# A change to a kernel

A Trainium2 kernel in raw Bass. Each change is traced through the code before it is run; then its result is given, and at the end why.

## The inputs

From the reference program:

~~~python
kernel_name = 'mk_gps_d2_gnn_r16_a771d1'
~~~

The reference program's inputs, by name, type and shape:

~~~text
x: float32 [625, 1024]
src: int32 [20000]
dst: int32 [20000]
edge_type_8: int32 [20000]
L0_gnn_weight: float32 [8, 1024, 1024]
L0_gnn_root: float32 [1024, 1024]
L0_gnn_bias: float32 [1024]
L0_gnn_w_gate: float32 [2048, 1024]
L0_gnn_b_gate: float32 [1024]
L0_mix_Wq: float32 [1024, 1024]
L0_mix_bq: float32 [1024]
L0_mix_Wk: float32 [1024, 1024]
L0_mix_bk: float32 [1024]
L0_mix_Wv: float32 [1024, 1024]
L0_mix_bv: float32 [1024]
L0_mix_Wo: float32 [1024, 1024]
L0_mix_bo: float32 [1024]
L0_ffn_q_nw: float32 [255, 1024]
L0_ffn_q_nb: float32 [255]
L0_ffn_q_w1: float32 [256, 1024, 16]
L0_ffn_q_b1: float32 [256, 16]
L0_ffn_q_w2: float32 [256, 16, 1024]
L0_ffn_q_b2: float32 [256, 1024]
L0_ffn_k_nw: float32 [255, 1024]
L0_ffn_k_nb: float32 [255]
L0_ffn_k_w1: float32 [256, 1024, 16]
L0_ffn_k_b1: float32 [256, 16]
L0_ffn_k_w2: float32 [256, 16, 1024]
L0_ffn_k_b2: float32 [256, 1024]
L0_ffn_v_nw: float32 [255, 1024]
L0_ffn_v_nb: float32 [255]
L0_ffn_v_w1: float32 [256, 1024, 16]
L0_ffn_v_b1: float32 [256, 16]
L0_ffn_v_w2: float32 [256, 16, 1024]
L0_ffn_v_b2: float32 [256, 1024]
L0_ffn_f_nw: float32 [255, 1024]
L0_ffn_f_nb: float32 [255]
L0_ffn_f_w1: float32 [256, 1024, 16]
L0_ffn_f_b1: float32 [256, 16]
L0_ffn_f_w2: float32 [256, 16, 1024]
L0_ffn_f_b2: float32 [256, 1024]
L1_gnn_W: float32 [1024, 1024]
L1_gnn_b: float32 [1024]
L1_mix_Wq: float32 [1024, 1024]
L1_mix_bq: float32 [1024]
L1_mix_Wk: float32 [1024, 1024]
L1_mix_bk: float32 [1024]
L1_mix_Wv: float32 [1024, 1024]
L1_mix_bv: float32 [1024]
L1_mix_Wo: float32 [1024, 1024]
L1_mix_bo: float32 [1024]
L1_ffn_index_b: int32 [128]
L1_ffn_index_t: int32 [128]
L1_ffn_sw1: float32 [512, 1024]
L1_ffn_sb1: float32 [512]
L1_ffn_sw2: float32 [512, 1024]
L1_ffn_sb2: float32 [512]
L1_ffn_sw3: float32 [1024, 512]
L1_ffn_sb3: float32 [1024]
L1_ffn_s_ln_g: float32 [512]
L1_ffn_s_ln_b: float32 [512]
L1_ffn_sg_w: float32 [1, 1024]
L1_ffn_sg_b: float32 [1]
L1_ffn_eg_w: float32 [8, 1024]
L1_ffn_eg_b: float32 [8]
L1_ffn_exp_bias: float32 [8]
L1_ffn_ew1: float32 [8, 512, 1024]
L1_ffn_eb1: float32 [8, 512]
L1_ffn_ew2: float32 [8, 512, 1024]
L1_ffn_eb2: float32 [8, 512]
L1_ffn_ew3: float32 [8, 1024, 512]
L1_ffn_eb3: float32 [8, 1024]
L1_ffn_sel_ln_g: float32 [512]
L1_ffn_sel_ln_b: float32 [512]
~~~

## The kernel

This version passes the check below. Parts that the changes do not touch are left out, as marked.

~~~python
from contextlib import ExitStack
import numpy as np
import concourse.bass as bass
from concourse import mybir
F32 = mybir.dt.float32
BF16 = mybir.dt.bfloat16
I32 = mybir.dt.int32
U32 = mybir.dt.uint32
ALU = mybir.AluOpType
ACT = mybir.ActivationFunctionType
AX_X = mybir.AxisListType.X
N = 625
T = 125
NT = N // T
HC = 313
NC2 = 2 * HC
D = 1024
P = 128
KC = D // P
R = 8
E_P = 125
HEAD = 64
LEAVES = 256
LEAF_W = 16
DEPTH = 8
GROUP_LEAVES = P // LEAF_W
GROUPS = LEAVES // GROUP_LEAVES
STEPS = GROUPS + NT - 1
UNROLL = 4
LOOPED = (STEPS - 1) // UNROLL * UNROLL
EXPERTS = 8
HID = 512
HK = HID // P
RING = 8
PAIRS = 4
EPS = 1e-5
COLS = {}
# ... lines 38 to 46 left out
NCOLS = _at
def route_jobs(f):
    return [(f"nodes_{f}", 2), (f"leaves_{f}", 2), (f"order_{f}", 4)]
def mix_jobs(layer):
    return [(f"q{layer}", 8), (f"k{layer}", 5), (f"v{layer}", 5), (f"kv{layer}", 8),
            (f"apply{layer}", 16), (f"o{layer}", 8)]
JOB = {}
# ... lines 54 to 64 left out
    JOB[_name] = _at
    _at += _n
ROUTE_STAGES = ("cnt", "pos", "cmp", "plan")
STAGES = (["ones", "xn0", "xn1", "norm1"] + [f"{k}_{f}" for f in "qkv" for k in ROUTE_STAGES]
          + ["post_q", "post_k", "y"] + [f"{k}_f" for k in ROUTE_STAGES] + ["post_f", "x_ffn0", "xn2", "adj", "xn3", "sh", "gather", "onehot"]
          + [f"z{e}" for e in range(EXPERTS)] + ["scatter"])
def stage(name):
    return STAGES.index(name) + 1
class Count:
    def __init__(self, n=0):
        self.n = n
        self.turn = 0
    def next(self, by=1):
        self.n += by
        return self.now()
    def now(self):
        return self.turn + self.n if not isinstance(self.turn, int) else self.n + self.turn
    def enter(self, i, per):
        self.turn = i * per
    def leave(self, turns_left, per):
        self.turn = 0
        self.n += turns_left * per
def gps_kernel(nc, xT, wts, tree_w, tree_b2, tree_tab, edges, cols, mix_rows, tree, ident_in, gate_cols, gate_rows, eb12, eb3,
# ... lines 88 to 90 left out
    with ctx:
        def sb(name, shape, dt=F32):
            return ctx.enter_context(nc.sbuf_tensor(name, shape, dt))
        def sem(name):
            return ctx.enter_context(nc.semaphore(name))
        x_dram = nc.dram_tensor("x_spill", (P, KC, NC2), F32).ap()
        in_dram = {f: nc.dram_tensor(f"sorted_in_{f}", (N, D), F32).ap() for f in "qkvf"}
        out_dram = {f: nc.dram_tensor(f"sorted_out_{f}", (N, D), F32).ap() for f in "qkvf"}
        counts_dram = nc.dram_tensor("relation_counts", (R, T, NT, NC2), F32).ap()
        big = sb("big", [P, 7, 5120])
        ring = [sb(f"ring{i}", [P, 1024]) for i in range(RING)]
        asum = sb("asum", [P, NT, NC2])
        tmp_a = sb("tmp_a", [P, 1024])
        tmp_b = sb("tmp_b", [P, 1024])
        mu = sb("mu", [P, NC2])
        rstd = sb("rstd", [P, NC2])
        ident = sb("ident", [P, P])
        ones = sb("ones", [P, P])
# ... lines 109 to 112 left out
        iota_n = sb("iota_n", [P, NC2])
        def feat(b):
            return big[:, b, 0:KC * NC2].rearrange("p (k n) -> p k n", k=KC)
        def tok(b):
            return big[0:T, b, :].rearrange("p (t d) -> p t d", t=NT)
        X, XN, B2, B3, B4, B5, B6 = (feat(i) for i in range(7))
        edge_f = big[0:E_P, 2, 0:3 * chunks].rearrange("p (a c) -> p a c", a=3)
        edge_i = big[0:E_P, 2, 1024:1024 + 3 * chunks].bitcast(I32).rearrange("p (a c) -> p a c", a=3)
        dst_f = edge_f[:, 1, :]
        key_f = edge_f[:, 2, :]
        iota_s = big[0:E_P, 3, 1024:1024 + 500].rearrange("p (r j) -> p r j", r=4)
        dst_hot = [big[0:E_P, 4, 1024 * u:1024 * u + HC].bitcast(BF16) for u in range(2)]
        src_hot = [big[0:E_P, 4, 2048 + 1024 * u:2048 + 1024 * u + 250].bitcast(BF16) for u in range(2)]
        counts_out = big[0:T, 5, 0:4 * NC2].rearrange("p (r n) -> p r n", r=4)
        rel = [big[0:T, 5 + u, 0:NT * NC2].rearrange("p (t n) -> p t n", t=NT) for u in range(2)]
        ps = [ctx.enter_context(nc.psum_tensor(f"pair{i}", [P, 1024], F32)) for i in range(PAIRS)]
        def halves(ap):
            return ap.rearrange("p (h c) -> p h c", h=2)
        def pair(j, rows=P):
            return halves(ps[j % PAIRS][0:rows, :])[:, :, 0:HC]
        piece_in = [sem(f"piece_in{i}") for i in range(RING)]
        pieces_used = sem("pieces_used")
        product_ready = sem("product_ready")
        psum_free = sem("psum_free")
        operands_ready = sem("operands_ready")
        squares_ready = sem("squares_ready")
        to_scalar = sem("to_scalar")
        from_scalar = sem("from_scalar")
        consts_in = sem("consts_in")
        x_in = sem("x_in")
        edges_in = sem("edges_in")
        iotas_ready = sem("iotas_ready")
        onehots_ready = sem("onehots_ready")
        onehots_used = sem("onehots_used")
        counts_taken = sem("counts_taken")
        staging_free = sem("staging_free")
        counts_stored = sem("counts_stored")
        rel_in = [sem(f"rel_in{u}") for u in range(2)]
        rel_used = sem("rel_used")
        rows_free = sem("rows_free")
        rows_in = sem("rows_in")
        out_ready = sem("out_ready")
# ... lines 155 to 225 left out
                     (gate_w.rearrange("p k n -> p (k n)"), gate_cols), (gate_b, gate_rows),
                     (eb_flat, eb12), (sel_gb, sel_rows), (eb3_sb, eb3)]
        block = ctx.enter_context(nc.Block())
        @block.sync
        def _(sp):
            sp.dma_start(edge_i, edges).then_inc(edges_in, 16)
            sp.dma_start(X, xT).then_inc(x_in, 16)
            for dst, src in ((ident[:], ident_in), (col[:], cols), (tree_sb[:], tree)):
                sp.dma_start(dst, src).then_inc(consts_in, 16)
            n = [0]
            def load_piece(src, turn=0):
                at = n[0]
                if at >= RING:
                    sp.wait_ge(pieces_used, turn * RING + (at + 1 - RING))
                sp.dma_start(ring[at % RING][:], src).then_inc(piece_in[at % RING], 16)
                n[0] += 1
            def load_run(first, count):
                if n[0] < RING:
                    for k in range(RING):
                        load_piece(wts[first + k])
                    first, count = first + RING, count - RING
                rounds = count // RING
                if rounds:
                    with sp.Fori(0, rounds) as i:
                        for k in range(RING):
                            load_piece(wts[bass.ds(i * RING + (first + k), 1)].rearrange(
                                "a p n -> (a p) n"), i)
                    n[0] += (rounds - 1) * RING
                for k in range(count % RING):
                    load_piece(wts[first + rounds * RING + k])
            def load_tree(fi):
                def load(step, which, turn=0):
                    g = sp.value_load(plan[0:1, fi, 0, bass.ds(step, 1)], min_val=0, max_val=GROUPS - 1)
                    load_piece(tree_w[bass.ds(g * 2 + (2 * GROUPS * fi + which), 1)].rearrange(
                        "a p n -> (a p) n"), turn)
                sp.wait_ge(operands_ready, stage(f"plan_{'qkvf'[fi]}"))
                load(0, 0)
                with sp.Fori(0, LOOPED // UNROLL) as i:
                    for u in range(UNROLL):
                        load(i * UNROLL + (u + 1), 0, i)
                        load(i * UNROLL + u, 1, i)
                n[0] += (LOOPED // UNROLL - 1) * 2 * UNROLL
                for step in range(LOOPED, STEPS):
                    if step + 1 < STEPS:
                        load(step + 1, 0)
                    load(step, 1)
            load_run(0, n_pieces["first"])
            for fi in range(3):
                load_tree(fi)
            load_run(n_pieces["first"], n_pieces["nodes_f"])
            load_tree(3)
            load_run(n_pieces["first"] + n_pieces["nodes_f"], n_pieces["last"])
            sp.wait_ge(out_ready, 1)
            sp.dma_start(out, X).then_inc(out_done, 16)
            sp.wait_ge(out_done, 16)
        @block.gpsimd
        def _(pool):
            pool.iota(iota_n[:], [[1, NC2]], base=0, channel_multiplier=0,
                      allow_small_or_imprecise_dtypes=True)
            pool.iota(token_id, [[T, NT]], base=0, channel_multiplier=1,
                      allow_small_or_imprecise_dtypes=True)
            pool.iota(leaf_less, [[1, EXPERTS]], base=-EXPERTS, channel_multiplier=0,
                      allow_small_or_imprecise_dtypes=True)
            pool.iota(iota_s, [[N, 4], [1, T]], base=0, channel_multiplier=0,
                      allow_small_or_imprecise_dtypes=True).then_inc(iotas_ready, 1)
            cd = counts_dram.rearrange("r p s n -> p r s n")
            pool.sem_inc(staging_free, 1)
            with pool.Fori(0, NT) as s:
                for q in range(2):
                    pool.wait_ge(counts_taken, s * 2 + (q + 2))
                    pool.dma_start(cd[:, 4 * q:4 * q + 4, bass.ds(s, 1), :].rearrange("p r s n -> p r (s n)"),
                                   counts_out).then_inc(counts_stored, 16)
                    pool.wait_ge(counts_stored, s * 32 + 16 * (q + 1))
                    pool.sem_inc(staging_free, 1)
            def bias_rows(layer):
                pool.wait_ge(rows_free, layer + 1)
                pool.dma_start(mix_rows_sb, mix_rows[layer:layer + 1, :]).then_inc(rows_in, 16)
            def scatter(f):
                fi = "qkvf".index(f)
                pool.wait_ge(operands_ready, stage(f"pos_{f}"))
                for t in range(NT):
                    pool.indirect_dma_start(
                        in_dram[f], bass.IndirectOffsetOnAxis(ap=rank_i[0:T, fi, t:t + 1].bitcast(U32), axis=0),
                        tok(2)[:, t, 0:D], None).then_inc(scattered, 16)
                pool.wait_ge(scattered, 16 * NT * (fi + 1))
            def load_sorted(f):
                pool.dma_start(tok(3)[:, :, 0:D], in_dram[f].rearrange("(t p) d -> p t d", p=T)
                               ).then_inc(sorted_in, 16)
            def rows_to_tokens(f):
                fi = "qkvf".index(f)
                pool.wait_ge(psum_free, JOB[f"steps_{f}"] + 2 * STEPS + PAIRS)
                pool.dma_start(out_dram[f].rearrange("(t p) d -> p t d", p=T), out_tok[f]
                               ).then_inc(out_stored, 16)
                pool.wait_ge(out_stored, 16 * (fi + 1))
                if f in "kv":
                    before = "turn_q" if f == "k" else "turn_k"
                    pool.wait_ge(psum_free, JOB[before] + 8 + PAIRS)
                for t in range(NT):
                    pool.indirect_dma_start(
# ... lines 325 to 328 left out
                    if at >= 2:
                        pool.wait_ge(b2_used, at - 1)
                    pool.indirect_dma_start(
                        (tmp_a, tmp_b)[at % 2][0:T, :], None, tree_b2[fi],
                        bass.IndirectOffsetOnAxis(ap=leaf_i[0:T, fi, t:t + 1].bitcast(U32), axis=0)
                    ).then_inc(b2_in[at % 2], 16)
            bias_rows(0)
            pool.wait_ge(operands_ready, stage("xn1"))
            pool.dma_start(x_dram, X).then_inc(x_spilled, 16)
            pool.dma_start(tab, tree_tab).then_inc(tables_in, 16)
            scatter("q")
            load_sorted("q")
            scatter("k")
            scatter("v")
            pool.wait_ge(psum_free, JOB["sort_q"] + 8 + PAIRS)
            load_sorted("k")
            rows_to_tokens("q")
            pool.wait_ge(psum_free, JOB["sort_k"] + 8 + PAIRS)
            load_sorted("v")
            rows_to_tokens("k")
            pool.dma_start(X, x_dram).then_inc(x_back, 16)
            rows_to_tokens("v")
            pool.wait_ge(operands_ready, stage("y"))
            pool.dma_start(tab, tree_tab).then_inc(tables_in, 16)
            scatter("f")
            load_sorted("f")
# ... lines 355 to 360 left out
        def _(pe):
# ... lines 362 to 364 left out
            def mm(o, lhsT, rhs, start, stop, inc=None):
                ins = pe.matmul(o, lhsT, rhs, start=start, stop=stop)
                if inc is not None:
                    ins.then_inc(inc, 1)
                elif held[0]:
                    ins.then_inc(pieces_used, held[0])
                    held[0] = 0
                return ins
            def begin():
                pe.wait_ge(psum_free, job.now() + 1)
                return ps[job.n % PAIRS]
            def taken_all():
                pe.wait_ge(psum_free, job.now() + PAIRS)
            def next_piece():
                n = piece.n
                pe.wait_ge(piece_in[n % RING], piece.turn * (16 // RING) + 16 * (n // RING + 1))
                piece.next()
                return ring[n % RING]
            def feature_major(lhs_rhs):
                acc = begin()
                last = len(lhs_rhs) - 1
                for k, (lhsT, rhs) in enumerate(lhs_rhs):
                    for h in range(2):
                        mm(acc[0:lhsT.shape[-1], 512 * h:512 * h + HC], lhsT,
                           rhs[:, HC * h:HC * (h + 1)], k == 0, k == last,
                           product_ready if (k, h) == (last, 1) else None)
                job.next()
            def weight_block(act, n_out=8):
                for _ in range(n_out):
                    w = next_piece()
                    feature_major([(w[:, P * k:P * (k + 1)], act[:, k, :]) for k in range(KC)])
                    held[0] += 1
# ... lines 397 to 413 left out
            def to_token_major(act):
                for t in range(NT):
                    acc = begin()
                    for k in range(KC):
                        ins = pe.transpose(acc[0:T, P * k:P * (k + 1)], act[:, k, T * t:T * (t + 1)],
                                           ident[:])
                    ins.then_inc(product_ready, 1)
                    job.next()
            squares = Count()
            def norm_sums(src, sq, kc):
                feature_major([(ones[:], src[:, k, :]) for k in range(kc)])
                acc = begin()
                for k in range(kc):
                    pe.wait_ge(squares_ready, squares.next())
                    for h in range(2):
                        mm(acc[:, 512 * h:512 * h + HC], ones[:], sq[:, k, HC * h:HC * (h + 1)],
                           k == 0, k == kc - 1, product_ready if (k, h) == (kc - 1, 1) else None)
                job.next()
            with pe.Fori(0, NT) as s:
                for q in range(2):
                    pe.wait_ge(counts_taken, s * 2 + (q + 1))
                    def chunk_pair(i, first, last):
                        for u in range(2):
                            pe.wait_ge(onehots_ready, s * (2 * chunks) + (i * 2 + (q * chunks + u + 1)))
                            for r in range(4):
                                for h in range(2):
                                    ins = pe.matmul(ps[r][0:T, 512 * h:512 * h + HC],
                                                    src_hot[u][:, T * r:T * (r + 1)],
                                                    dst_hot[u][:, HC * h:HC * (h + 1)],
                                                    start=first and u == 0, stop=last and u == 1)
                            ins.then_inc(onehots_used, 1)
                    chunk_pair(0, True, False)
                    with pe.Fori(1, chunks // 2 - 1) as i:
                        chunk_pair(i, False, False)
                    chunk_pair(chunks // 2 - 1, False, True)
            pe.wait_ge(counts_taken, 2 * NT + 1)
            pe.wait_ge(operands_ready, stage("ones"))
            pe.wait_ge(x_in, 16)
            pe.wait_ge(consts_in, 48)
            norm_sums(X, B2, KC)
            pe.wait_ge(operands_ready, stage("xn0"))
            to_token_major(XN)
            weight_block(XN)
            taken_all()
            with pe.Fori(0, R // 2) as i:
                job.enter(i, 36)
                piece.enter(i, 16)
                for u in range(2):
                    pe.wait_ge(rel_in[u], i * 16 + 16)
                    for h in range(2):
                        acc = begin()
# ... lines 465 to 532 left out
            def turn_rows(b):
                for m in range(KC):
                    acc = begin()
                    for t in range(NT):
                        at = T * t if t < 4 else 512
                        ins = pe.transpose(acc[:, at:at + T], tok(b)[:, t, P * m:P * (m + 1)],
                                           ident[0:T, 0:T])
                    ins.then_inc(product_ready, 1)
                    job.next()
            def tree_steps(f):
                fi = "qkvf".index(f)
                def hidden(step):
                    acc = begin()
                    w = next_piece()
                    tile = pe.value_load(plan[0:1, fi, 1, bass.ds(step, 1)], min_val=0, max_val=NT - 1)
                    for k in range(KC):
                        mm(acc[:, 0:T], w[:, P * k:P * (k + 1)], B4[:, k, bass.ds(tile * T, T)],
                           k == 0, k == KC - 1, product_ready if k == KC - 1 else None)
                    held[0] += 1
                    job.next()
                def output(parity, behind):
                    pe.wait_ge(psum_free, job.now() + (1 - behind + PAIRS))
                    acc = begin()
                    w = next_piece()
                    for h in range(2):
                        mm(acc[0:T, 512 * h:512 * h + 512], hid[:, 2 + parity, :],
                           w[:, 512 * h:512 * h + 512], True, True, product_ready if h else None)
                    held[0] += 1
                    job.next()
# ... lines 562 to 718 left out
        def _(act):
            told = Count()
            def out_taken(j):
                act.wait_ge(psum_free, j + 1 + PAIRS)
            def squares(src, sq, kc):
                for k in range(kc):
                    act.wait_ge(to_scalar, told.next())
                    act.activation(sq[:, k, :], src[:, k, :], ACT.Square).then_inc(squares_ready, 1)
            def sqrt_rstd(j):
                out_taken(j)
                act.activation(rstd[:], rstd[:], ACT.Sqrt).then_inc(from_scalar, 1)
            def exp_min(shape_of):
                act.wait_ge(to_scalar, told.next())
                act.activation(shape_of(tmp_b), shape_of(tmp_a), ACT.Exp).then_inc(from_scalar, 1)
            def mix(layer):
                for _ in range(KC):
                    exp_min(lambda t: t[:, 0:NC2])
                for _ in range(NT):
                    exp_min(lambda t: t[0:T, :])
            def tree_steps(f):
# ... lines 739 to 741 left out
                def hidden(step, parity):
                    g = act.value_load(plan[0:1, fi, 0, bass.ds(step, 1)], min_val=0, max_val=GROUPS - 1)
                    act.wait_ge(product_ready, job.now() + 1)
                    act.activation(hid[:, parity, :], ps[job.n % PAIRS][:, 0:T], func,
                                   bias=col[:, bass.ds(g + COLS[f"{f}_b1"], 1)]).then_inc(from_scalar, 1)
                act.wait_ge(operands_ready, stage(f"plan_{f}"))
                hidden(0, 0)
# ... lines 749 to 755 left out
                for step in range(LOOPED + 1, STEPS):
                    hidden(step, step % 2)
                    job.n += 2
            act.wait_ge(x_in, 16)
            squares(XN, B2, KC)
            sqrt_rstd(JOB["ln0"] + 1)
            act.wait_ge(counts_stored, 16 * 2 * NT)
            with act.Fori(0, R // 2) as i:
                for u in range(2):
                    act.wait_ge(rel_used, i * 2 + (u + 1))
                    act.dma_start(rel[u], counts_dram[bass.ds(i * 2 + u, 1)].rearrange(
                        "a p t n -> (a p) t n")).then_inc(rel_in[u], 16)
            act.wait_ge(psum_free, JOB["gate"] + PAIRS)
            act.wait_ge(consts_in, 48)
            for k in range(KC):
                act.activation(B3[:, k, :], B4[:, k, :], ACT.Tanh).then_inc(from_scalar, 1)
            mix(0)
            squares(XN, B2, KC)
# ... lines 774 to 776 left out
            act.wait_ge(to_scalar, told.next())
            act.activation(rstd[:], rstd[:], ACT.Sqrt).then_inc(from_scalar, 1)
            for f in "qkv":
                tree_steps(f)
# ... lines 781 to 805 left out
            with act.Fori(0, EXPERTS // 2) as i:
                told.enter(i, 2)
                for u in range(2):
                    j = JOB["exp"] + 4 * u
                    act.wait_ge(product_ready, i * 8 + (j + 1))
                    act.activation(tmp_a[:, 0:HID], ps[j % PAIRS][:, 0:HID], ACT.Silu).then_inc(from_scalar, 1)
                    act.wait_ge(to_scalar, told.next())
                    act.activation(c0, c0, ACT.Sqrt).then_inc(from_scalar, 1)
        @block.vector
        def _(v):
            job = Count()
            heard = Count()
            def product(rows=P):
                v.wait_ge(product_ready, job.now() + 1)
                p = pair(job.n, rows)
                job.next()
                return p
            def wide(rows=P):
                v.wait_ge(product_ready, job.now() + 1)
                p = ps[job.n % PAIRS][0:rows, :]
                job.next()
                return p
            def scalar_done():
                v.wait_ge(from_scalar, heard.next())
            def bias(name, k=0):
                return col[:, COLS[name] + k:COLS[name] + k + 1]
            def layernorm(src, dst, kc, eps, ready, unbiased=False, affine=False):
                v.drain()
                v.tensor_scalar(halves(mu[:]), product(), 1.0 / (kc * P), None,
                                ALU.mult).then_inc(psum_free, 1)
                v.drain()
                for k in range(kc):
                    v.tensor_tensor(dst[:, k, :], src[:, k, :], mu[:], ALU.subtract).then_inc(to_scalar, 1)
                if unbiased:
                    v.tensor_scalar(halves(rstd[:]), product(), 1.0 / (kc * P - 1), None,
                                    ALU.mult).then_inc(psum_free, 1)
                    scalar_done()
                    v.tensor_scalar(rstd[:], rstd[:], eps, None, ALU.add).then_inc(to_scalar, 1)
                else:
                    v.tensor_scalar(halves(rstd[:]), product(), 1.0 / (kc * P), eps, ALU.mult,
                                    ALU.add).then_inc(psum_free, 1)
                scalar_done()
                v.reciprocal(rstd[:], rstd[:])
                v.drain()
                for k in range(kc):
                    if affine:
                        v.scalar_tensor_tensor(dst[:, k, :], dst[:, k, :], bias("ln_g", k), rstd[:],
                                               ALU.mult, ALU.mult)
                    else:
                        ins = v.tensor_tensor(dst[:, k, :], dst[:, k, :], rstd[:], ALU.mult)
                if affine:
                    v.drain()
                    for k in range(kc):
                        ins = v.tensor_scalar(dst[:, k, :], dst[:, k, :], bias("ln_b", k), None, ALU.add)
                ins.then_inc(operands_ready, 1)
                assert ready in STAGES
                v.drain()
            def take_token_major(b):
                for t in range(NT):
                    v.tensor_copy(tok(b)[:, t, 0:D], wide(T)).then_inc(psum_free, 1)
            def add_product(acc, k, name=None):
                dst = halves(acc[:, k, :])
                if name is None:
                    v.tensor_tensor(dst, product(), dst, ALU.add).then_inc(psum_free, 1)
                else:
                    v.scalar_tensor_tensor(dst, product(), bias(name, k), dst, ALU.add,
                                           ALU.add).then_inc(psum_free, 1)
            def feature_map(dst, p, lower, b):
                if b is None:
                    v.tensor_scalar(lower(tmp_a), p, 0.0, None, ALU.min).then_inc(to_scalar, 1)
                    v.tensor_scalar(dst, p, 0.0, None, ALU.max)
                else:
                    v.tensor_scalar(lower(tmp_a), p, b, 0.0, ALU.add, ALU.min).then_inc(to_scalar, 1)
                    v.tensor_scalar(dst, p, b, 0.0, ALU.add, ALU.max)
                scalar_done()
                v.drain()
                v.tensor_tensor(dst, dst, lower(tmp_b), ALU.add).then_inc(psum_free, 1)
# ... lines 883 to 909 left out
            def route_ffn(f):
# ... lines 911 to 959 left out
                v.tensor_copy(plan[:, fi, :, :], turns[:, 0:2 * STEPS].rearrange(
                    "p (a i) -> p a i", a=2)).then_inc(operands_ready, 1)
                v.tensor_copy(halves(leaf_sorted[f]), product()).then_inc(psum_free, 1)
                v.drain()
            def take_turned(dst):
                for m in range(KC):
                    p = wide()
                    v.tensor_copy(dst[:, m, 0:4 * T], p[:, 0:4 * T])
                    v.tensor_copy(dst[:, m, 4 * T:N], p[:, 512:512 + T]).then_inc(psum_free, 1)
            def tree_steps(f):
                fi = "qkvf".index(f)
                def load(which, step):
                    return v.value_load(plan[0:1, fi, which, bass.ds(step, 1)], min_val=0,
                                        max_val=(GROUPS, NT)[which] - 1)
                def hidden(g, tile, parity):
                    scalar_done()
                    v.scalar_tensor_tensor(hid[:, 2 + parity, :], leaf_sorted[f][:, bass.ds(tile * T, T)],
                                           col[:, bass.ds(g + COLS["row_leaf"], 1)], hid[:, parity, :],
                                           ALU.is_equal, ALU.mult).then_inc(psum_free, 1)
                    job.next()
                def output(tile):
                    acc = out_flat[f][:, bass.ds(tile * D, D)]
                    v.tensor_tensor(acc, wide(T), acc, ALU.add).then_inc(psum_free, 1)
# ... lines 983 to 1003 left out
            def add_b2(f):
                fi = "qkvf".index(f)
                for t in range(NT):
                    at = fi * NT + t
                    v.wait_ge(rows_back[t], 16 * (fi + 1))
                    v.wait_ge(b2_in[at % 2], 16 * (at // 2 + 1))
                    row = tok(2)[:, t, 0:D]
                    v.tensor_tensor(row, row, (tmp_a, tmp_b)[at % 2][0:T, :], ALU.add).then_inc(b2_used, 1)
                v.drain()
            v.memset(asum[:], 0.0)
            v.memset(ones[:], 1.0).then_inc(operands_ready, 1)
            v.sem_inc(psum_free, PAIRS)
            v.sem_inc(onehots_used, 2)
            v.sem_inc(counts_taken, 1)
            v.sem_inc(rel_used, 2)
            v.wait_ge(edges_in, 16)
            v.tensor_copy(edge_f, edge_i)
            v.drain()
            v.scalar_tensor_tensor(key_f, edge_f[:, 2, :], float(N), edge_f[:, 0, :], ALU.mult, ALU.add)
            v.drain()
            v.wait_ge(iotas_ready, 1)
            with v.Fori(0, NT) as s:
                for q in range(2):
                    with v.Fori(0, chunks // 2) as i:
                        for u in range(2):
                            c = i * 2 + u
                            v.wait_ge(onehots_used, s * (2 * chunks) + (i * 2 + (q * chunks + u + 1)))
                            v.tensor_scalar(dst_hot[u], iota_n[0:E_P, :], dst_f[:, bass.ds(c, 1)], None,
                                            ALU.is_equal)
                            v.tensor_scalar(src_hot[u], iota_s, key_f[:, bass.ds(c, 1)], None,
                                            ALU.is_equal).then_inc(onehots_ready, 1)
                    v.wait_ge(onehots_used, s * (2 * chunks) + ((q + 1) * chunks + 2))
                    v.wait_ge(staging_free, s * 2 + (q + 1))
                    for r in range(4):
                        ins = v.tensor_copy(halves(counts_out[:, r, :]), pair(r, T))
                    ins.then_inc(counts_taken, 1)
                    v.tensor_scalar(key_f, key_f, -4.0 * N if q == 0 else 4.0 * N - T, None, ALU.add)
                    v.drain()
            v.wait_ge(x_in, 16)
            v.wait_ge(consts_in, 48)
            layernorm(X, XN, KC, EPS, "xn0")
            take_token_major(2)
            for m in range(KC):
                v.tensor_scalar(halves(B4[:, m, :]), product(), bias("gnn0_b", m), None,
                                ALU.add).then_inc(psum_free, 1)
            v.drain()
            with v.Fori(0, R // 2) as i:
                job.enter(i, 36)
                for u in range(2):
                    for h in range(2):
                        v.tensor_scalar(mu[:, HC * h:HC * (h + 1)], wide()[:, 0:HC], 1.0, None,
                                        ALU.max).then_inc(psum_free, 1)
                    v.drain()
                    v.reciprocal(mu[:], mu[:])
                    v.drain()
                    for m in range(KC):
                        v.tensor_tensor(halves(B3[:, m, :]), product(), halves(mu[:]),
                                        ALU.mult).then_inc(psum_free, 1)
                    v.tensor_tensor(asum[0:T, :, :], asum[0:T, :, :], rel[u], ALU.add).then_inc(rel_used, 1)
                    for m in range(KC):
                        add_product(B4, m)
# ... lines 1065 to 1073 left out
            for m in range(KC):
                v.scalar_tensor_tensor(halves(tmp_a[:, 0:NC2]), product(), bias("gate_b", m),
                                       halves(B3[:, m, :]), ALU.add, ALU.mult).then_inc(psum_free, 1)
                v.drain()
                v.tensor_tensor(X[:, m, :], X[:, m, :], tmp_a[:, 0:NC2], ALU.add)
# ... lines 1079 to 1091 left out
            add_b2("q")
            v.engine_nop().then_inc(operands_ready, 1)
            take_turned(B6)
            take_turned(B4)
            v.wait_ge(out_stored, 16)
            tree_steps("v")
            add_b2("k")
            v.engine_nop().then_inc(operands_ready, 1)
            v.memset(B3[:, :, N:NC2], 0.0)
            v.drain()
# ... lines 1102 to 1301 left out
def by_output(w):
    k, n = w.shape
    return w.reshape(k // P, P, n // P, P).transpose(2, 1, 0, 3).reshape(n // P, P, k)
def by_row(w):
    return w.reshape(-1, P, 1024)
def interleave(*blocks):
    return np.stack(blocks, 1).reshape(-1, *blocks[0].shape[1:])
def columns(vec):
    return vec.reshape(-1, P).T
def tree_pieces(w1, w2):
    first = by_output(w1.transpose(1, 0, 2).reshape(D, LEAVES * LEAF_W))
    return interleave(first, by_row(w2.reshape(LEAVES * LEAF_W, D)))
def tree_tables():
    leaf = np.arange(P)
    out = np.zeros((P, 512), np.float32)
    out[:, 0:P] = leaf[:, None] <= leaf[None, :]
    for lt in range(2):
        out[:, P * (lt + 1):P * (lt + 2)] = (leaf + P * lt)[:, None]
        out[:, 3 * P + GROUPS * lt:3 * P + GROUPS * (lt + 1)] = (
            (leaf + P * lt)[:, None] < GROUP_LEAVES * (np.arange(GROUPS) + 1))
    out.view(np.uint32)[:, 448:512] = 0x3F803F80
    return out
def tree_matrix():
    m = np.zeros((LEAVES, LEAVES), np.float32)
    for leaf in range(LEAVES):
        node = 0
        for level in range(DEPTH):
            right = leaf >> (DEPTH - 1 - level) & 1
            m[node, leaf] = 1.0 if right else -1.0
            node = 2 * node + 1 + right
    return m
def kernel(**a):
# ... lines 1334 to 1357 left out
    def padded(nb):
        return np.concatenate([nb, np.zeros(1, nb.dtype)])
# ... lines 1360 to 1373 left out
    chunks = n_edges // E_P
# ... lines 1375 to 1392 left out
    args = [nc.dram_tensor("in_" + k, v.shape, mybir.dt.from_np(v.dtype), kind="ExternalInput").ap()
            for k, v in arrays.items()]
    out = nc.dram_tensor("out", (P, KC, NC2), F32, kind="ExternalOutput").ap()
    xT_, wts_, tree_w_, b2q, b2k, b2v, b2f, *rest = args
    first = 8 + 8 * R + 16 + 32 + 6
# ... lines 1398 to 1403 left out
~~~

## The check

Each version is built for the chip and then run in the instruction-level simulator with its race detector on. The run must end, and the outputs must be finite and agree with the reference within bounds. A version can fail by a data race, a semaphore race, a deadlock, NaN or inf, wrong values, a read of memory that it has not written, or a refusal by the build. The simulator fills memory that was never written with NaN and refuses most reads of bytes that still belong to an earlier tile. The race detector takes semaphore waits and drains, with what follows from them, as order. Queue order serves between TensorE's matmuls and transposes, except in the row-tile case below; on another engine it does not order a compute instruction's write after an earlier compute instruction's read, whatever the distance. It also counts as data races, when nothing orders them, two engines on one PSUM bank and 32-partition quadrant, reads included; two matmuls from different row tiles of one tiling mode into one bank and quadrant; and two Pool instructions in which different Q7 cores both read or both write the same 16 partitions, the cores being counted from each operand's start partition. A wait on an engine's compute instruction covers its earlier compute instructions. Most reads of SBUF or PSUM bytes last written under another tensor's name are refused, padding included.

## Change 1, to the kernel above

~~~diff
--- before.py
+++ after.py
@@ -19,6 +19,8 @@
 KC = D // P
 R = 8
 E_P = 125
+BUCKETS = R * NT
+PACK = 2 * P
 HEAD = 64
 LEAVES = 256
 LEAF_W = 16
@@ -116,14 +118,35 @@
         def tok(b):
             return big[0:T, b, :].rearrange("p (t d) -> p t d", t=NT)
         X, XN, B2, B3, B4, B5, B6 = (feat(i) for i in range(7))
-        edge_f = big[0:E_P, 2, 0:3 * chunks].rearrange("p (a c) -> p a c", a=3)
-        edge_i = big[0:E_P, 2, 1024:1024 + 3 * chunks].bitcast(I32).rearrange("p (a c) -> p a c", a=3)
-        dst_f = edge_f[:, 1, :]
-        key_f = edge_f[:, 2, :]
-        iota_s = big[0:E_P, 3, 1024:1024 + 500].rearrange("p (r j) -> p r j", r=4)
-        dst_hot = [big[0:E_P, 4, 1024 * u:1024 * u + HC].bitcast(BF16) for u in range(2)]
-        src_hot = [big[0:E_P, 4, 2048 + 1024 * u:2048 + 1024 * u + 250].bitcast(BF16) for u in range(2)]
-        counts_out = big[0:T, 5, 0:4 * NC2].rearrange("p (r n) -> p r n", r=4)
+        packs = (E_P * chunks + BUCKETS * (PACK - 1)) // PACK
+        packs += packs % 2
+        slots = 2 * packs
+        wide_area = big[:, 2:7, :].rearrange("p a n -> p (a n)")
+        counts = wide_area[0:T, 0:BUCKETS * NC2]
+        passed_packs = wide_area[0:1, 0:packs * BUCKETS].rearrange("p (k b) -> p k b", k=packs)
+        hot_flat = wide_area[0:E_P, 5120:5120 + BUCKETS * chunks]
+        run_flat = wide_area[0:E_P, 11520:11520 + BUCKETS * chunks]
+        in_bucket = hot_flat.rearrange("p (b c) -> p b c", b=BUCKETS)
+        place = run_flat.rearrange("p (b c) -> p b c", b=BUCKETS)
+        edge_i = big[0:E_P, 6, 0:3 * chunks].bitcast(I32).rearrange("p (a c) -> p a c", a=3)
+        edge_f = big[0:E_P, 6, 512:512 + 3 * chunks].rearrange("p (a c) -> p a c", a=3)
+        bucket_f, place_f = (big[0:E_P, 6, 1024 + 160 * i:1024 + 160 * i + chunks] for i in range(2))
+        place_i, slot_i = (big[0:E_P, 6, 1344 + 160 * i:1344 + 160 * i + chunks].bitcast(I32)
+                           for i in range(2))
+        records = big[0:E_P, 6, 1664:1664 + 2 * chunks].rearrange("p (c a) -> p c a", a=2)
+        no_record = big[:, 6, 2048:2048 + 2 * slots]
+        before_b, in_part, in_all, packs_b, ends_b, first_b, packs_bi = (
+            big[0:E_P, 6, 3072 + BUCKETS * i:3072 + BUCKETS * (i + 1)] for i in range(7))
+        sorted_rec = tmp_a[:, 0:2 * slots].rearrange("p (c a) -> p c a", a=2)
+        src_hot = [tmp_a[:, 512 + T * u:512 + T * (u + 1)].bitcast(BF16).rearrange(
+            "p (c j) -> p c j", c=2) for u in range(2)]
+        dst_hot = [buf[:].bitcast(BF16).rearrange("p (c n) -> p c n", c=2) for buf in (mu, rstd)]
+        tri_p = tmp_b[:, 0:P]
+        pack_f = tmp_b[0:1, 256:256 + packs]
+        pack_bucket = tmp_b[0:1, 512:512 + packs].bitcast(I32)
+        rec_dram = nc.dram_tensor("edge_records", (P * slots, 2), F32).ap()
+        tok_dram = nc.dram_tensor("tokens_spill", (T, 5120), F32).ap()
+        u_dram = nc.dram_tensor("root_spill", (P, KC, NC2), F32).ap()
         rel = [big[0:T, 5 + u, 0:NT * NC2].rearrange("p (t n) -> p t n", t=NT) for u in range(2)]
         ps = [ctx.enter_context(nc.psum_tensor(f"pair{i}", [P, 1024], F32)) for i in range(PAIRS)]
         def halves(ap):
@@ -142,10 +165,19 @@
         x_in = sem("x_in")
         edges_in = sem("edges_in")
         iotas_ready = sem("iotas_ready")
+        blank_ready = sem("blank_ready")
+        blank_stored = sem("blank_stored")
+        in_part_ready = sem("in_part_ready")
+        bucket_sums = sem("bucket_sums")
+        places_ready = sem("places_ready")
+        records_stored = sem("records_stored")
+        records_in = sem("records_in")
+        tail_clear = sem("tail_clear")
         onehots_ready = sem("onehots_ready")
-        onehots_used = sem("onehots_used")
-        counts_taken = sem("counts_taken")
-        staging_free = sem("staging_free")
+        pack_done = sem("pack_done")
+        pack_taken = sem("pack_taken")
+        root_spilled = sem("root_spilled")
+        root_back = sem("root_back")
         counts_stored = sem("counts_stored")
         rel_in = [sem(f"rel_in{u}") for u in range(2)]
         rel_used = sem("rel_used")
@@ -229,6 +261,7 @@
         @block.sync
         def _(sp):
             sp.dma_start(edge_i, edges).then_inc(edges_in, 16)
+            sp.dma_start(tri_p, tree_tab[:, 0:P]).then_inc(edges_in, 16)
             sp.dma_start(X, xT).then_inc(x_in, 16)
             for dst, src in ((ident[:], ident_in), (col[:], cols), (tree_sb[:], tree)):
                 sp.dma_start(dst, src).then_inc(consts_in, 16)
@@ -285,18 +318,19 @@
             pool.iota(token_id, [[T, NT]], base=0, channel_multiplier=1,
                       allow_small_or_imprecise_dtypes=True)
             pool.iota(leaf_less, [[1, EXPERTS]], base=-EXPERTS, channel_multiplier=0,
-                      allow_small_or_imprecise_dtypes=True)
-            pool.iota(iota_s, [[N, 4], [1, T]], base=0, channel_multiplier=0,
                       allow_small_or_imprecise_dtypes=True).then_inc(iotas_ready, 1)
-            cd = counts_dram.rearrange("r p s n -> p r s n")
-            pool.sem_inc(staging_free, 1)
-            with pool.Fori(0, NT) as s:
-                for q in range(2):
-                    pool.wait_ge(counts_taken, s * 2 + (q + 2))
-                    pool.dma_start(cd[:, 4 * q:4 * q + 4, bass.ds(s, 1), :].rearrange("p r s n -> p r (s n)"),
-                                   counts_out).then_inc(counts_stored, 16)
-                    pool.wait_ge(counts_stored, s * 32 + 16 * (q + 1))
-                    pool.sem_inc(staging_free, 1)
+            pool.wait_ge(blank_ready, 1)
+            pool.dma_start(rec_dram.rearrange("(p c) a -> p (c a)", p=P), no_record).then_inc(blank_stored, 16)
+            pool.wait_ge(blank_stored, 16)
+            pool.wait_ge(places_ready, 1)
+            for c in range(chunks):
+                pool.indirect_dma_start(
+                    rec_dram, bass.IndirectOffsetOnAxis(ap=place_i[:, c:c + 1].bitcast(U32), axis=0),
+                    records[:, c, :], None).then_inc(records_stored, 16)
+            pool.wait_ge(records_stored, 16 * chunks)
+            pool.dma_start(sorted_rec.rearrange("p c a -> p (c a)"),
+                           rec_dram.rearrange("(p c) a -> p (c a)", p=P)).then_inc(records_in, 16)
+            pool.memset(big[0:T, 6, :], 0.0).then_inc(tail_clear, 1)
             def bias_rows(layer):
                 pool.wait_ge(rows_free, layer + 1)
                 pool.dma_start(mix_rows_sb, mix_rows[layer:layer + 1, :]).then_inc(rows_in, 16)
@@ -429,25 +463,12 @@
                         mm(acc[:, 512 * h:512 * h + HC], ones[:], sq[:, k, HC * h:HC * (h + 1)],
                            k == 0, k == kc - 1, product_ready if (k, h) == (kc - 1, 1) else None)
                 job.next()
-            with pe.Fori(0, NT) as s:
-                for q in range(2):
-                    pe.wait_ge(counts_taken, s * 2 + (q + 1))
-                    def chunk_pair(i, first, last):
-                        for u in range(2):
-                            pe.wait_ge(onehots_ready, s * (2 * chunks) + (i * 2 + (q * chunks + u + 1)))
-                            for r in range(4):
-                                for h in range(2):
-                                    ins = pe.matmul(ps[r][0:T, 512 * h:512 * h + HC],
-                                                    src_hot[u][:, T * r:T * (r + 1)],
-                                                    dst_hot[u][:, HC * h:HC * (h + 1)],
-                                                    start=first and u == 0, stop=last and u == 1)
-                            ins.then_inc(onehots_used, 1)
-                    chunk_pair(0, True, False)
-                    with pe.Fori(1, chunks // 2 - 1) as i:
-                        chunk_pair(i, False, False)
-                    chunk_pair(chunks // 2 - 1, False, True)
-            pe.wait_ge(counts_taken, 2 * NT + 1)
             pe.wait_ge(operands_ready, stage("ones"))
+            pe.wait_ge(edges_in, 32)
+            pe.wait_ge(in_part_ready, 1)
+            pe.matmul(ps[3][0:E_P, 0:BUCKETS], tri_p[0:E_P, 0:E_P], in_part, start=True, stop=True)
+            pe.matmul(ps[3][0:E_P, 512:512 + BUCKETS], ones[0:E_P, 0:E_P], in_part, start=True,
+                      stop=True).then_inc(bucket_sums, 1)
             pe.wait_ge(x_in, 16)
             pe.wait_ge(consts_in, 48)
             norm_sums(X, B2, KC)
@@ -455,6 +476,22 @@
             to_token_major(XN)
             weight_block(XN)
             taken_all()
+            def count_pack(n, u):
+                pe.wait_ge(onehots_ready, n + 1)
+                pe.wait_ge(pack_taken, n + 1)
+                for c in range(2):
+                    for h in range(2):
+                        ins = pe.matmul(ps[u][0:T, 512 * h:512 * h + HC], src_hot[u % 2][:, c, :],
+                                        dst_hot[u % 2][:, c, HC * h:HC * (h + 1)], start=c == 0,
+                                        stop=c == 1)
+                ins.then_inc(pack_done, 1)
+            with pe.Fori(0, packs // PAIRS) as i:
+                for u in range(PAIRS):
+                    count_pack(i * PAIRS + u, u)
+            for n in range(packs // PAIRS * PAIRS, packs):
+                count_pack(n, n % PAIRS)
+            pe.wait_ge(pack_taken, packs + PAIRS)
+            pe.wait_ge(root_back, 32)
             with pe.Fori(0, R // 2) as i:
                 job.enter(i, 36)
                 piece.enter(i, 16)
@@ -759,7 +796,16 @@
             act.wait_ge(x_in, 16)
             squares(XN, B2, KC)
             sqrt_rstd(JOB["ln0"] + 1)
-            act.wait_ge(counts_stored, 16 * 2 * NT)
+            act.wait_ge(psum_free, JOB["rel"] + PAIRS)
+            act.dma_start(tok_dram, big[0:T, 2, :]).then_inc(root_spilled, 16)
+            act.dma_start(u_dram, B4).then_inc(root_spilled, 16)
+            act.wait_ge(pack_taken, packs + PAIRS)
+            act.dma_start(counts_dram.rearrange("r p t n -> p r (t n)"),
+                          counts.rearrange("p (r m) -> p r m", r=R)).then_inc(counts_stored, 16)
+            act.wait_ge(counts_stored, 16)
+            act.wait_ge(root_spilled, 32)
+            act.dma_start(big[0:T, 2, :], tok_dram).then_inc(root_back, 16)
+            act.dma_start(B4, u_dram).then_inc(root_back, 16)
             with act.Fori(0, R // 2) as i:
                 for u in range(2):
                     act.wait_ge(rel_used, i * 2 + (u + 1))
@@ -1013,32 +1059,84 @@
             v.memset(asum[:], 0.0)
             v.memset(ones[:], 1.0).then_inc(operands_ready, 1)
             v.sem_inc(psum_free, PAIRS)
-            v.sem_inc(onehots_used, 2)
-            v.sem_inc(counts_taken, 1)
+            v.sem_inc(pack_done, 2)
+            v.sem_inc(pack_taken, PAIRS)
             v.sem_inc(rel_used, 2)
-            v.wait_ge(edges_in, 16)
+            v.memset(no_record, -1.0).then_inc(blank_ready, 1)
+            v.wait_ge(edges_in, 32)
             v.tensor_copy(edge_f, edge_i)
-            v.drain()
-            v.scalar_tensor_tensor(key_f, edge_f[:, 2, :], float(N), edge_f[:, 0, :], ALU.mult, ALU.add)
-            v.drain()
             v.wait_ge(iotas_ready, 1)
-            with v.Fori(0, NT) as s:
-                for q in range(2):
-                    with v.Fori(0, chunks // 2) as i:
-                        for u in range(2):
-                            c = i * 2 + u
-                            v.wait_ge(onehots_used, s * (2 * chunks) + (i * 2 + (q * chunks + u + 1)))
-                            v.tensor_scalar(dst_hot[u], iota_n[0:E_P, :], dst_f[:, bass.ds(c, 1)], None,
-                                            ALU.is_equal)
-                            v.tensor_scalar(src_hot[u], iota_s, key_f[:, bass.ds(c, 1)], None,
-                                            ALU.is_equal).then_inc(onehots_ready, 1)
-                    v.wait_ge(onehots_used, s * (2 * chunks) + ((q + 1) * chunks + 2))
-                    v.wait_ge(staging_free, s * 2 + (q + 1))
-                    for r in range(4):
-                        ins = v.tensor_copy(halves(counts_out[:, r, :]), pair(r, T))
-                    ins.then_inc(counts_taken, 1)
-                    v.tensor_scalar(key_f, key_f, -4.0 * N if q == 0 else 4.0 * N - T, None, ALU.add)
-                    v.drain()
+            v.drain()
+            source, dest, kind = (edge_f[:, k, :] for k in range(3))
+            v.tensor_scalar(place_f, source, float(T), None, ALU.is_ge)
+            v.drain()
+            for k in range(2, NT):
+                v.scalar_tensor_tensor(place_f, source, float(T * k), place_f, ALU.is_ge, ALU.add)
+                v.drain()
+            v.scalar_tensor_tensor(bucket_f, kind, float(NT), place_f, ALU.mult, ALU.add)
+            v.scalar_tensor_tensor(records[:, :, 0], place_f, -float(T), source, ALU.mult, ALU.add)
+            v.tensor_copy(records[:, :, 1], dest)
+            v.drain()
+            every = [E_P, BUCKETS, chunks]
+            v.tensor_tensor(in_bucket, bucket_f.unsqueeze(1).broadcast_to(every),
+                            iota_n[0:E_P, 0:BUCKETS].unsqueeze(2).broadcast_to(every), ALU.is_equal)
+            v.drain()
+            v.tensor_tensor_scan(run_flat, ones[0:E_P, 0:1].broadcast_to([E_P, BUCKETS * chunks]),
+                                 hot_flat, 0.0, ALU.mult, ALU.add)
+            v.drain()
+            v.memset(before_b[:, 0:1], 0.0)
+            v.tensor_copy(before_b[:, 1:BUCKETS], place[:, 0:BUCKETS - 1, chunks - 1])
+            v.drain()
+            v.tensor_tensor(in_part, place[:, :, chunks - 1], before_b, ALU.subtract
+                            ).then_inc(in_part_ready, 1)
+            v.drain()
+            v.wait_ge(bucket_sums, 1)
+            v.tensor_scalar(in_all, ps[3][0:E_P, 512:512 + BUCKETS], float(PACK - 1), None, ALU.add)
+            v.tensor_tensor(first_b, ps[3][0:E_P, 0:BUCKETS], in_part, ALU.subtract)
+            v.drain()
+            v.tensor_copy(packs_bi.bitcast(I32), in_all)
+            v.drain()
+            v.tensor_scalar(packs_bi.bitcast(I32), packs_bi.bitcast(I32), PACK.bit_length() - 1, None,
+                            ALU.logical_shift_right)
+            v.drain()
+            v.tensor_copy(packs_b, packs_bi.bitcast(I32))
+            v.drain()
+            v.tensor_tensor_scan(ends_b, ones[0:E_P, 0:1].broadcast_to([E_P, BUCKETS]), packs_b, 0.0,
+                                 ALU.mult, ALU.add)
+            v.drain()
+            v.tensor_tensor(first_b, first_b, before_b, ALU.subtract)
+            v.tensor_tensor(packs_b, ends_b, packs_b, ALU.subtract)
+            v.drain()
+            v.scalar_tensor_tensor(first_b, packs_b, float(PACK), first_b, ALU.mult, ALU.add)
+            v.drain()
+            v.scalar_tensor_tensor(place, place, -1.0, first_b.unsqueeze(2).broadcast_to(every), ALU.add,
+                                   ALU.add)
+            v.drain()
+            v.tensor_tensor(place, place, in_bucket, ALU.mult)
+            v.drain()
+            v.tensor_reduce(place_f, place.rearrange("p b c -> p c b"), AX_X, ALU.add)
+            v.drain()
+            v.tensor_copy(place_i, place_f)
+            v.drain()
+            v.tensor_scalar(slot_i, place_i, P.bit_length() - 1, None, ALU.logical_shift_right)
+            v.drain()
+            v.tensor_scalar(place_i, place_i, P - 1, None, ALU.bitwise_and)
+            v.drain()
+            v.tensor_copy(bucket_f, slot_i)
+            v.tensor_copy(place_f, place_i)
+            v.drain()
+            v.scalar_tensor_tensor(place_f, place_f, float(slots), bucket_f, ALU.mult, ALU.add)
+            v.drain()
+            v.tensor_copy(place_i, place_f).then_inc(places_ready, 1)
+            v.tensor_tensor(passed_packs, ends_b[0:1, :].unsqueeze(1).broadcast_to([1, packs, BUCKETS]),
+                            iota_n[0:1, 0:packs].unsqueeze(2).broadcast_to([1, packs, BUCKETS]), ALU.is_le)
+            v.drain()
+            v.tensor_reduce(pack_f, passed_packs, AX_X, ALU.add)
+            v.drain()
+            v.tensor_scalar(pack_f, pack_f, float(BUCKETS - 1), None, ALU.min)
+            v.drain()
+            v.tensor_copy(pack_bucket, pack_f)
+            v.drain()
             v.wait_ge(x_in, 16)
             v.wait_ge(consts_in, 48)
             layernorm(X, XN, KC, EPS, "xn0")
@@ -1047,6 +1145,39 @@
                 v.tensor_scalar(halves(B4[:, m, :]), product(), bias("gnn0_b", m), None,
                                 ALU.add).then_inc(psum_free, 1)
             v.drain()
+            v.memset(big[0:T, 3, :], 0.0)
+            v.memset(big[0:T, 5, :], 0.0)
+            v.wait_ge(root_spilled, 32)
+            v.memset(big[0:T, 2, :], 0.0)
+            v.memset(big[0:T, 4, :], 0.0)
+            v.wait_ge(records_in, 16)
+            v.wait_ge(tail_clear, 1)
+            v.drain()
+            def pack_onehots(n, u):
+                v.wait_ge(pack_done, n + 1)
+                v.tensor_tensor(src_hot[u], iota_n[:, 0:T].unsqueeze(1).broadcast_to([P, 2, T]),
+                                sorted_rec[:, bass.ds(n * 2, 2), 0:1].broadcast_to([P, 2, T]), ALU.is_equal)
+                for c in range(2):
+                    at = sorted_rec[:, bass.ds(n * 2 + c, 1), 1:2].rearrange("p c a -> p (c a)")
+                    ins = v.tensor_scalar(dst_hot[u][:, c, :], iota_n[:], at, None, ALU.is_equal)
+                ins.then_inc(onehots_ready, 1)
+            def add_pack(n, u):
+                b = v.value_load(pack_bucket[:, bass.ds(n, 1)], min_val=0, max_val=BUCKETS - 1)
+                acc = halves(counts[:, bass.ds(b * NC2, NC2)])
+                v.wait_ge(pack_done, n + 3)
+                v.tensor_tensor(acc, pair(u, T), acc, ALU.add).then_inc(pack_taken, 1)
+                v.drain()
+            pack_onehots(0, 0)
+            looped = (packs - 1) // PAIRS * PAIRS
+            with v.Fori(0, looped // PAIRS) as i:
+                for u in range(PAIRS):
+                    pack_onehots(i * PAIRS + (u + 1), (u + 1) % 2)
+                    add_pack(i * PAIRS + u, u)
+            for n in range(looped, packs):
+                if n + 1 < packs:
+                    pack_onehots(n + 1, (n + 1) % 2)
+                add_pack(n, n % PAIRS)
+            v.wait_ge(root_back, 32)
             with v.Fori(0, R // 2) as i:
                 job.enter(i, 36)
                 for u in range(2):
~~~

### Trace

1. The hunks, in order.
- Constants: BUCKETS = 8·5 = 40 and PACK = 256.
- Views: `counts`, `hot_flat`, `run_flat` and `passed_packs` over `big` planes 2 to 6; edge, place, record and bucket scratch in plane 6; `sorted_rec` and `src_hot` in tmp_a; `dst_hot` in mu and rstd; `tri_p`, `pack_f` and `pack_bucket` in tmp_b; three DRAM tensors.
- Semaphores: onehots_used, counts_taken and staging_free go; blank, in_part, bucket, place, record, tail, pack and root semaphores come.
- SP: a second DMA on edges_in.
- Pool: blank fill, `chunks` indirect scatters, reload, and a memset of plane 6.
- PE: two bucket matmuls into ps[3], and the `count_pack` loops.
- ACT: spills plane 2 and B4, stores counts, reloads both.
- Vector: bucket sorting, plane clears, `pack_onehots` and `add_pack`.

2. Do the views fit? `hot_flat` starts at 5120 and `run_flat` at 11520, so they are disjoint while 40·chunks ≤ 6400, that is chunks ≤ 160. The value of chunks is not printed. At 160, packs = (20000 + 10200)//256 = 117, made even to 118, and slots = 236. Then `sorted_rec` has 472 columns, below 512. `src_hot` ends at 762. `records` ends at 1984, before 2048. `no_record` ends at 2520, before 3072. `passed_packs` has 4720 columns, inside plane 2. `run_flat` ends at 17920, before plane 6 at 20480. `counts` needs 25040 of 25600. At this bound everything fits.

3. Are the pack semaphores live? Vector gives pack_done 2 and pack_taken 4. `pack_onehots(0)` waits for 1 and `pack_onehots(1)` for 2, both met. `pack_onehots(2)` waits for 3, which pack 0's matmuls give. `add_pack(n)` waits for n+3, exactly pack n done. `count_pack(4)` waits for pack_taken 5, which `add_pack(0)` supplies before ps[0] is reused. With 118 packs both loops cover 116, then 116 and 117. The final value is 118+4 = 122, what PE and ACT await. No cycle here.

4. Is ps[3] safe for the bucket sums? PE writes both banks and increments bucket_sums, and Vector waits for 1 before reading. The next use of ps[3] is job 3, in `to_token_major`, after PE waits for `stage("xn0")`. Vector signals that after its ps[3] reads. The two matmuls use the pair's two different banks, each with start=True. This closes.

5. Are the spill and restore ordered? ACT waits for `JOB["rel"] + PAIRS` before reading tok(2) and B4. Vector waits `root_spilled, 32` before `v.memset(big[0:T, 2, :], 0.0)` and the plane 4 clear. Planes 3 and 5 are not spilled, and their earlier scratch accesses sit behind drains. ACT stores counts after pack_taken reaches packs+4 and waits for the full 16. It then reloads under root_back, which PE and Vector both await at 32. The rel loads into planes 5 and 6 follow counts_stored on ACT too.

6. Are the one-hot buffers reused safely? The write of `dst_hot[u]` waits for the PE completion two packs earlier. mu and rstd are free of layernorm users before these writes. `tri_p` occupies columns 0:128 of tmp_b, and Vector writes only columns from 256 on. The DMA of `sorted_rec` touches columns of tmp_a below `src_hot`, and Vector waits `records_in, 16` first.

7. Are the scattered places and records valid at the DMA? Vector writes `records[:, :, 0]` and `records[:, :, 1]`, drains, and later writes place_i with `.then_inc(places_ready, 1)`. The wait on that increment covers the earlier Vector writes. Pool first fills rec_dram and waits blank_stored at 16, so fill and scatter are ordered. It waits `records_stored, 16 * chunks` before reading rec_dram back. The full total implies all scatters landed.

8. Who else touches plane 6 when Pool clears it? Pool's line is `pool.memset(big[0:T, 6, :], 0.0).then_inc(tail_clear, 1)`, partitions 0 to 124, columns 0 to 5119. Its preceding waits are blank_ready 1, blank_stored 16, places_ready 1 and records_stored 16·chunks. These protect `no_record`, `records` and `place_i` from the clear. PE's read of in_part is also covered, since Vector passed bucket_sums before places_ready.

9. Does Vector read plane 6 after signalling places_ready? Its next instruction is `v.tensor_tensor(passed_packs, ends_b[0:1, :].unsqueeze(1)...`. `ends_b` is index 4 of the seven arrays, so it lies at plane 6 columns 3072 + 160 = 3232 to 3271, partition 0. Pool's memset covers exactly those bytes.

10. Can an edge order that read before the memset? The places_ready increment belongs to the preceding `v.tensor_copy(place_i, place_f)`, and a wait on it covers earlier Vector instructions only. The drain after the `passed_packs` write orders Vector with itself and sends Pool nothing. records_stored is incremented by DMAs that depend on places_ready, not on the `ends_b` read. Vector's wait on tail_clear comes much later and orders only what follows the clear. No edge joins the read and the write in either direction. The long run of scatters makes the read early in time, but elapsed time is not an order. The overview page of the Trainium skill says the engines run in parallel and synchronize only through semaphores.

11. Could a build refusal or bad value come first? Integer shift and AND act on int32 views; the skill's raw-bit section calls them exact on the lane. Places stay below 2^24. The `dst_hot` scalar pointer is an fp32 [P,1]. Blank records of -1 match no iota value. GpSimd's memset is in SBUF only. Nothing printed points to a refusal, a hang or an unwritten read.

12. Forecast: packs, PSUM, spill and scatter paths close on their semaphores. The fault left is Pool's memset of plane 6 against Vector's read of `ends_b[0:1, :]`, unordered on every schedule. A detector that counts only waits and drains should report it as a data race.

Verdict before the run: it fails with a data race (chance of passing: 7 in 100).

### Result

The version failed with a data race.

~~~text
RaceCondition: Single-core race (core 0)
WRITE(big) without proper synchronization with prior op READ(big) which is DVE instruction #36, but this WRITE is only synchronized with DVE instructions through #35.
Prior Instruction I-10617 : DVE TensorTensor out=[dt.float32@big_set+10240:[[35840, 1], [1, 4720]]] in=[dt.float32@big_set+33952:[[35840, 1], [0, 118], [1, 40]], dt.float32@iota_n_set:[[626, 1], [1, 118], [0, 40]]] op=AluOpType.is_le 
Current Instruction I-2190 :  PL Memset out=[dt.float32@big_set+30720:[[35840, 125], [1, 5120]]] mode=Const constant=0  update:S[tail_clear]++1
~~~

## Trying a fix

Steps 8 to 10 found this fault. DVE instruction #36 is the `passed_packs` read of `ends_b` at big+33952; I-2190 is Pool's plane 6 memset, synchronized only through #35, the `place_i` copy carrying `places_ready`. The increment must move to #36, plane 6's last sorting reader.

~~~diff
--- before.py
+++ after.py
@@ -1128,7 +1128,8 @@
             v.scalar_tensor_tensor(place_f, place_f, float(slots), bucket_f, ALU.mult, ALU.add)
             v.drain()
-            v.tensor_copy(place_i, place_f).then_inc(places_ready, 1)
+            v.tensor_copy(place_i, place_f)
             v.tensor_tensor(passed_packs, ends_b[0:1, :].unsqueeze(1).broadcast_to([1, packs, BUCKETS]),
-                            iota_n[0:1, 0:packs].unsqueeze(2).broadcast_to([1, packs, BUCKETS]), ALU.is_le)
+                            iota_n[0:1, 0:packs].unsqueeze(2).broadcast_to([1, packs, BUCKETS]), ALU.is_le
+                            ).then_inc(places_ready, 1)
             v.drain()
             v.tensor_reduce(pack_f, passed_packs, AX_X, ALU.add)
~~~

A wait on `places_ready` now covers the `ends_b` read and, as an earlier Vector instruction, the `place_i` copy, so both the scatters and the memset are ordered. The `passed_packs` comparison waits on nothing from Pool, so no cycle arises, and the count stays at one. Later sorting work reads only plane 2 and tmp_b. The remaining risk is a second fault in the pack loop or the spill that the first race hid. Chance of passing: 86 in 100.

The patched version passed the check.

The run confirms under this check that the patch cures the fault; the patched version was not run on a chip. It gives up the overlap of the scatters with the `passed_packs` comparison. "must move" is too strong: waiting before the memset for `stage("xn0")` on `operands_ready` would also follow the read. "waits on nothing from Pool" overlooks Vector's earlier `iotas_ready` wait, which Pool meets before its own waits.

## Why change 1 failed

The rule comes from the check: between Vector and Pool only waits and drains, with what follows from them, give order, and a wait covers an instruction and its earlier ones, not the one behind it. Before the change Pool's counting code did not clear plane 6. In `big` it wrote `iota_s` in plane 3, for which Vector waited on `iotas_ready`, and it read `counts_out` in plane 5 after `counts_taken` from Vector's last copy, while Vector's next copies waited for `staging_free`.

On a chip the overview skill page calls such unsynced access a real hazard. An early memset would zero `ends_b` and send packs to wrong buckets. The `chunks` scatters in between make that unlikely in time; not run.

The trace in hindsight. The forecast was right, and by the real cause. Steps 9 and 10 decided it, and both hold. Step 2 tested the layout at an assumed chunks of 160, whose value is left out; the message prints `[0, 118]` and 4720, which agrees with its pack count.

To carry over. When another engine overwrites a region that holds several scratch arrays, find the last uses of each array in it, reads and writes, and check that the waits before the overwrite cover them, directly or through other waits, and not merely the last write of the data handed over.
